# A change to a kernel

A Trainium2 kernel in raw Bass. Each change is traced through the code before it is run; then its result is given, and at the end why.

## The inputs

From the reference program:

~~~python
kernel_name = 'mk_recurrent_d1_jaxref_r8_f075e5'
~~~

The reference program's inputs, by name, type and shape:

~~~text
L0_attn_x: float32 [2, 1024, 128]
L0_attn_W_in: float32 [384, 128]
L0_attn_conv_w: float32 [192, 4]
L0_attn_conv_b: float32 [192]
L0_attn_W_gates: float32 [384, 192]
L0_attn_b_gates: float32 [384]
L0_attn_forget_base: float32 [192]
L0_attn_W_out: float32 [128, 192]
L0_ffn_Wqkv: float32 [6, 128, 3072]
L0_ffn_q_scale: float32 [6, 64]
L0_ffn_k_scale: float32 [6, 64]
L0_ffn_Wo: float32 [6, 1024, 128]
L0_ffn_ln_g: float32 [6, 128]
L0_ffn_ln_b: float32 [6, 128]
L0_ffn_W1: float32 [6, 128, 682]
L0_ffn_b1: float32 [6, 682]
L0_ffn_W2: float32 [6, 341, 128]
L0_ffn_b2: float32 [6, 128]
~~~

## The kernel

This version passes the check below. Parts that the changes do not touch are left out, as marked.

~~~python
import math
from contextlib import ExitStack
import numpy as np
import concourse.bass as bass
# ... lines 5 to 10 stand in the diff
P = 128
B, SEQ, DIM = 2, 1024, 128
TILES = SEQ // P
HIDDEN, CONV_K = 192, 4
HID_LO, HID_HI = P, HIDDEN - P
DEPTH, HEADS, DH, WINDOW = 6, 16, 64, 32
INNER = HEADS * DH
HP = HEADS // 2
# ... lines 19 to 21 left out
MASKED = -1e30
LN_EPS = 1e-5
NORM_FLOOR_SQ = 1e-24
STEPS = DEPTH * TILES
LOOP = 6
DRAIN = 5
COLS = 512
SM_G, SM_B, SM_B2, SM_VAL, SM_GATE = 0, 1, 2, 3, 6
SMALL = 9
def valid(step):
    return not isinstance(step, int) or 0 <= step < STEPS
def valid(step):
    return not isinstance(step, int) or 0 <= step < STEPS
# ... lines 35 to 66 left out
def fill(order, i, what):
# ... lines 68 to 70 left out
    full = order(LOOP)
# ... lines 72 to 75 left out
def build(nc, a):
    with ExitStack() as ctx:
        def sb(name, shape, dt=F32):
            return ctx.enter_context(nc.sbuf_tensor(name, shape, dt))
        def sem(name):
            return ctx.enter_context(nc.semaphore(name))
        x = sb("x", [P, B, 1 + SEQ])
        xmid = sb("xmid", [P, B, 1 + SEQ])
# ... lines 84 to 91 left out
def recurrent_branch(nc, a, x, branch, ident, eps_col, s_const, w):
    with ExitStack() as ctx:
        def sb(name, shape, dt=F32):
            return ctx.enter_context(nc.sbuf_tensor(name, shape, dt))
        def sem(name):
            return ctx.enter_context(nc.semaphore(name))
# ... lines 98 to 130 left out
        s_xh, s_conv, s_f, s_i, s_al, s_a2, s_be, s_g = (sem("r_xh"), sem("r_conv"), sem("r_forget"), sem("r_input"),
                                                         sem("r_alpha"), sem("r_alpha_sq"), sem("r_beta"), sem("r_gate"))
        s_dr, s_h = sem("r_drive"), sem("r_h")
        s_out = sem("r_branch")
# ... lines 135 to 141 left out
        with nc.Block() as block:
            @block.sync
            def _(sp):
# ... lines 145 to 157 left out
                sp.dma_start(w.rot[:, :, :], a["rot"]).then_inc(w.consts, 16)
                sp.dma_start(w.scales[:, :, :].rearrange("p l d -> p (l d)"), a["scales"].partition_broadcast(P)).then_inc(w.consts, 16)
                sp.dma_start(w.mask[:, :, :], a["mask"]).then_inc(w.consts, 16)
                sp.dma_start(w.first[:, :, :], a["first"]).then_inc(w.consts, 16)
                w.load_first(sp)
            @block.gpsimd
            def _(pool):
                nc.gpsimd.memset(eps_col[:, :], LN_EPS).then_inc(s_set, 1)
                nc.gpsimd.memset(one_col[:, :], 1e-6).then_inc(s_set, 1)
                nc.gpsimd.memset(xh[:, :, 0:CONV_K - 1], 0.0).then_inc(s_set, 1)
                nc.gpsimd.memset(x[:, :, 0:1], 0.0).then_inc(s_set, 1)
# ... lines 169 to 174 stand in the diff
                for t in range(NT):
                    dve.wait_ge(s_x[t // PART], 16)
                    v.bn_stats(stats[:, t, :], xt[:, t, :]).then_inc(s_st, 1)
# ... lines 178 to 181 left out
                v.tensor_scalar(ve[:, :], mv[:, :, 1], LN_EPS, None, ALU.add).then_inc(s_ve, 1)
                dve.wait_ge(s_y0, 1)
                v.tensor_tensor(nw[:, :], rstd[:, :], rstd[:, :], ALU.mult).then_inc(s_nw, 1)
                dve.wait_ge(s_nw, 1)
                v.tensor_tensor(nw[:, :], nw[:, :], ve[:, :], ALU.mult).then_inc(s_nw, 1)
                dve.wait_ge(s_nw, 2)
                v.tensor_scalar(nw[:, :], nw[:, :], -0.5, 1.5, ALU.mult, ALU.add).then_inc(s_nw, 1)
                dve.wait_ge(s_nw, 3)
                v.tensor_tensor(rstd[:, :], rstd[:, :], nw[:, :], ALU.mult).then_inc(s_nw, 1)
                dve.wait_ge(s_nw, 4)
                for t in range(NT):
                    v.tensor_scalar(xt[:, t, :], xt[:, t, :], mv[:, t, 0:1], rstd[:, t:t + 1],
                                    ALU.subtract, ALU.mult).then_inc(s_xn, 1)
# ... lines 195 to 255 left out
            def _(act):
# ... lines 257 to 291 left out
            def _(pe):
                mm = nc.tensor.matmul
# ... lines 294 to 308 left out
                def from_y(c0, b):
                    hi = slice(HID_HI * b, HID_HI * (b + 1))
                    for half in range(2):
                        cols = slice(half * COLS, (half + 1) * COLS)
# ... lines 313 to 329 left out
                for b in range(B):
                    pe.wait_ge(s_i, 3)
                    pe.wait_ge(s_h, 4 + 2 * b)
                    hi = slice(HID_HI * b, HID_HI * (b + 1))
                    for half in range(2):
                        cols = slice(half * COLS, (half + 1) * COLS)
                        mm(ps[:, 2 * b + half, :], wo_lo[:, :], gate[:, b, cols], start=True, stop=False)
                        m = mm(ps[:, 2 * b + half, :], wo_hi[hi, :], gate[hi, 2, cols], start=False, stop=True)
# ... lines 338 to 340 left out
def layer_tiles(nc, ctx, a, xmid):
    def sb(name, shape, dt=F32):
        return ctx.enter_context(nc.sbuf_tensor(name, shape, dt))
    def sem(name):
        return ctx.enter_context(nc.semaphore(name))
# ... lines 346 to 352 stand in the diff
    w.ln_gb = sb("ln_gb", [P, SM_B2])
    w.b2 = sb("b2", [P, 2])
# ... lines 355 to 362 stand in the diff
    w.v_own = per_stream("v_own", [P, INNER])
    w.v_back = per_stream("v_back", [P, INNER])
    w.qbd = sb("qbd", [P, HP, 4, 2, WINDOW])
# ... lines 366 to 377 stand in the diff
        sp.dma_start(w.ln_gb[:, :], a["small"][l, :, 0:SM_B2]).then_inc(w.gb_in, 16)
    def load_w1(sp, l):
        sp.dma_start(w.w1[:, :], a["W1"][l, :, :]).then_inc(w.w1_in, 16)
    def load_b1(sp, l):
        sp.dma_start(w.b1[:, :], a["small"][l, :, SM_VAL:SMALL]).then_inc(w.w1_in, 16)
    def load_w2(sp, l):
        sp.dma_start(w.w2[:, 0:2, :], a["W2"][l, 0:2 * P, :].rearrange("(c p) n -> p c n", p=P)).then_inc(w.w2_in, 16)
        sp.dma_start(w.w2[0:FF - 2 * P, 2, :], a["W2"][l, 2 * P:FF, :]).then_inc(w.w2_in, 16)
# ... lines 386 to 399 stand in the diff
            g.memset(w.v_own[b][:, :], 0.0)
            g.memset(w.v_back[b][:, :], 0.0)
        g.memset(w.qbd[:, :, :, :, :], 0.0)
        g.memset(w.pbd[:, :, :, :, :, :], 0.0)
        g.memset(xmid[:, :, 0:1], 0.0)
        g.memset(w.ones[:, :], 1.0)
# ... lines 406 to 412 stand in the diff
        def sb(name, shape, dt=F32):
            return ctx.enter_context(nc.sbuf_tensor(name, shape, dt))
        def sem(name):
# ... lines 416 to 425 stand in the diff
        t2 = sb("t2", [P, 2 * INNER])
        qkr = per_stream("qkr", [P, 2 * INNER])
        v_new = per_stream("v_new", [P, INNER])
        pr = per_stream("pr", [P, HP, 2, 2 * WINDOW])
        rmax, rsum, rrec = (per_stream(n, [P, 2 * HP]) for n in ("rmax", "rsum", "rrec"))
        oT = sb("oT", [P, HP, 2, 2 * WINDOW])
        fx, fc, fsq, fxn, diag = (sb(n, [P, B, P]) for n in ("fx", "fc", "fsq", "fxn", "diag"))
        hid = sb("hid", [P, len(FF_CHUNKS), B, P])
        ps_qn = [ctx.enter_context(nc.psum_tensor(f"ps_qn{i}", [P, COLS], F32)) for i in range(2)]
        ps_tr = [ctx.enter_context(nc.psum_tensor(f"ps_tr{i}", [P, COLS], F32)) for i in range(2)]
        ps_s = ctx.enter_context(nc.psum_tensor("ps_s", [P, HP, 2, 2 * WINDOW], F32))
# ... lines 437 to 451 stand in the diff
        s_full, s_read = sem("scores_filled"), sem("scores_read")
        max_ready, shifted, exp_ready, sum_ready, rec_ready, probs_ready = map(streams, (
            "max_ready", "shifted", "exp_ready", "sum_ready", "rec_ready", "probs_ready"))
        fx_ready, diag_ready, fxn_ready, gel_ready = map(sem, (
            "fx_ready", "diag_ready", "fxn_ready", "gelu_ready"))
        NEWTON = 11
        def layer_of(step):
            return step // TILES
        def cols(step, lead):
# ... lines 461 to 466 stand in the diff
        def wait_fill(eng, sems, order, i, what):
            if exists(order, i, what):
                bank, n = fill(order, i, what)
                eng.wait_ge(sems[bank], n)
        def ring_free(eng, done, bank, count):
# ... lines 472 to 486 stand in the diff
                def move_v(i, b):
                    j = i - 1
                    if not valid(j):
                        return
                    if isinstance(j, int) and j == 0:
                        sp.wait_ge(cleared, 1)
                    else:
                        wait_fill(sp, pv_full, pv_order, i, ("pv", b, 1))
                    sp.dma_start(v_back[b][0:WINDOW, :], v_own[b][P - WINDOW:P, :]).then_inc(v_carried[b], 16)
                    wait_fill(sp, qn_done, qn_order, j, ("qkv", b, 5))
                    sp.dma_start(v_back[b][WINDOW:P, :], v_new[b][0:P - WINDOW, :]).then_inc(v_moved[b], 16)
                    sp.wait_ge(v_carried[b], (j + 1) * 16)
                    sp.dma_start(v_own[b][:, :], v_new[b][:, :]).then_inc(v_moved[b], 16)
                def load_next_wqkv(l):
                    i = l * TILES + TILES - 1
                    wait_fill(sp, qn_full, qn_order, i, ("qkv", 1, 1))
# ... lines 503 to 510 stand in the diff
                    again = 0 < l < DEPTH
                    for b in range(B):
# ... lines 513 to 525 left out
                    if again:
                        wait_fill(sp, qn_full, qn_order, i + 3, ("up", 2))
# ... lines 528 to 548 left out
                    else:
                        move_v(i + TILES - 1, 1)
            @block.tensor
            def _(pe):
                mm, tr = nc.tensor.matmul, nc.tensor.transpose
                def flat(t):
                    return t[:, :, :].rearrange("p b t -> p (b t)")
                def next_bank(i, what):
                    bank, n = fill(qn_order, i, what)
                    ring_free(pe, qn_done, bank, n)
                    return bank
                def qkv(i, b, chunks):
                    if not valid(i):
# ... lines 562 to 572 stand in the diff
                        return
                    pe.wait_ge(probs_ready[b], j + 1)
                    for f in range(2):
                        bank, n = fill(tr_order, i, ("probs", b, f))
                        ring_free(pe, tr_done, bank, n)
                        for m in range(4):
                            last = tr(ps_tr[bank][:, m * P:(m + 1) * P],
                                      pr[b][:, 4 * f + m, :, :].rearrange("p u k -> p (u k)"), ident[:, :])
                        last.then_inc(tr_full[bank], 1)
                def transpose_qk(i, b, k):
# ... lines 583 to 586 left out
                    for f in (2 * k, 2 * k + 1):
                        bank, n = fill(tr_order, i, ("qk", b, f))
                        ring_free(pe, tr_done, bank, n)
                        for m in range(4):
                            last = tr(ps_tr[bank][:, m * P:(m + 1) * P], qkr[b][:, (4 * f + m) * P:(4 * f + m + 1) * P],
                                      ident[:, :])
                        last.then_inc(tr_full[bank], 1)
                def scores(i, b):
# ... lines 595 to 599 left out
                    if b:
                        pe.wait_ge(s_read, 2 * j + 1)
                    else:
                        wait_prev(pe, s_read, 2 * j, j)
                    for hp in range(HP):
                        for u in range(2):
                            for odd in range(2):
                                w = 2 * u + odd
                                last = mm(ps_s[64 * odd:64 * odd + 64, hp, u, :],
# ... lines 609 to 611 left out
                def probs_v(i, b):
# ... lines 613 to 617 left out
                    for f in range(2):
# ... lines 619 to 621 left out
                        for m in range(8):
                            hp, odd = 4 * f + m // 2, m % 2
                            v = (v_own if odd else v_back)[b]
                            for h in range(2):
                                head = 2 * hp + h
                                last = mm(ps_pv[bank][DH * h:DH * (h + 1), m * DH:(m + 1) * DH], v[:, head * DH:(head + 1) * DH],
                                          pbd[:, hp, odd, h, :, :].rearrange("p u q -> p (u q)"), start=True, stop=True)
                        last.then_inc(pv_full[bank], 1)
                def out_projection(i, b):
# ... lines 631 to 635 left out
                    if valid(j):
# ... lines 637 to 639 left out
                        for hp in range(HP):
                            last = mm(ps_pv[bank][:, 0:P], wo[:, hp, :], oT[:, hp, :, :].rearrange("p a c -> p (a c)"),
                                      start=(hp == 0), stop=(hp == HP - 1))
                    if b == 0 and valid(m):
                        pe.wait_ge(w2_in, (layer_of(m) + 1) * 32)
                        wait_fill(pe, qn_done, qn_order, i - 1, ("up", 2))
                        for c, (r, w) in enumerate(FF_CHUNKS):
                            last = mm(ps_pv[bank][:, DOWN], w2[0:w, c, :], hid[0:w, c, :, :].rearrange("p b t -> p (b t)"),
                                      start=(c == 0), stop=(c == len(FF_CHUNKS) - 1))
                    if b == 0 and valid(n):
                        wait_fill(pe, qn_done, qn_order, i, "centre")
                        for s in range(B):
                            last = mm(ps_pv[bank][:, VAR + s:VAR + s + 1], fsq[:, s, :], mean_col[:, :], start=True, stop=True)
                    if b == 0 or not valid(n):
                        last.then_inc(pv_full[bank], 1)
                def ffn_broadcast(i):
# ... lines 656 to 660 left out
                    mm(ps_pv[bank][:, DOWN], ones[:, :], flat(diag), start=True, stop=True).then_inc(pv_full[bank], 1)
                def ffn_centre(i):
# ... lines 663 to 665 left out
                    pe.wait_ge(fx_ready, n + 1)
                    bank = next_bank(i, "centre")
                    mm(ps_qn[bank][:, 0:B * P], centre_w[:, :], flat(fx), start=True, stop=True).then_inc(qn_full[bank], 1)
                def ffn_up(i, c):
# ... lines 670 to 672 left out
                    if c == 0:
                        pe.wait_ge(w1_in, (layer_of(m) + 1) * 32)
                        pe.wait_ge(fxn_ready, m + 1)
                    r, w = FF_CHUNKS[c]
                    bank = next_bank(i, ("up", c))
# ... lines 678 to 684 stand in the diff
                    if b == 0:
                        ffn_centre(i)
                    qkv(i, b, (2, 3))
                    out_projection(i, b)
                    transpose_qk(i, b, 0)
                    if b == 0:
                        qkv(i, b, (4,))
                    else:
                        ffn_up(i, 0)
                    transpose_qk(i, b, 1)
                    if b == 0:
                        qkv(i, b, (5,))
                    else:
                        ffn_up(i, 1)
                    scores(i, b)
                    if b == 1:
                        qkv(i, b, (4, 5))
                        ffn_up(i, 2)
                        ffn_broadcast(i)
                pe.wait_ge(cleared, 1)
                pe.wait_ge(centre_ready, 1)
                steps(pe, half)
            @block.scalar
            def _(act):
# ... lines 709 to 711 left out
                def evac_probs(i, b):
# ... lines 713 to 717 left out
                    for k in range(2):
                        bank, n = fill(tr_order, i, ("probs", b, k))
                        act.wait_ge(tr_full[bank], n)
                        for u in range(2):
                            rows = slice(DH * u, DH * (u + 1))
                            last = f(pbd[rows, 4 * k:4 * k + 4, :, :, u, :].rearrange("p m a h q -> p (m a h) q"),
# ... lines 724 to 753 left out
                def evac_qk(i, b):
# ... lines 755 to 761 left out
                    for k in range(2):
                        bank, n = fill(tr_order, i, ("qk", b, k))
                        act.wait_ge(tr_full[bank], n)
                        for h in range(2):
                            rows = slice(DH * h, DH * (h + 1))
                            last = f(qbd[rows, 4 * k:4 * k + 4, :, h, :],
                                     ps_tr[bank][rows, :].rearrange("p (m w q) -> p m w q", m=4, w=4), ACT.Copy)
                        last.then_inc(tr_done[bank], 1)
                    act.wait_ge(k_carried[b], j + 1)
                    for k in range(2):
                        bank, n = fill(tr_order, i, ("qk", b, 2 + k))
                        act.wait_ge(tr_full[bank], n)
                        f(kT[b][:, 4 * k:4 * k + 4, WINDOW:],
                          ps_tr[bank][:, :].rearrange("p (m t) -> p m t", m=4), ACT.Copy).then_inc(tr_done[bank], 1)
# ... lines 776 to 780 left out
                def ffn_square(i):
# ... lines 782 to 785 left out
                    act.wait_ge(qn_full[bank], k)
# ... lines 787 to 791 left out
                    f(fsq[:, :, :].rearrange("p b t -> p (b t)"), ps_qn[bank][:, 0:B * P], ACT.Square).then_inc(qn_done[bank], 1)
                def ffn_gelu(i, c):
# ... lines 794 to 797 left out
                    act.wait_ge(qn_full[bank], k)
                    if c == 0 and not (isinstance(m, int) and m == 0):
                        wait_fill(act, pv_full, pv_order, i, ("out", 0))
# ... lines 801 to 807 stand in the diff
                    if b == 0:
                        ffn_square(i)
                    evac_qkv(i, b, (2, 3))
                    if b == 0:
# ... lines 812 to 824 stand in the diff
            def _(dve):
                v = nc.vector
                def shift_in(i, b):
                    if not valid(i):
# ... lines 829 to 836 stand in the diff
                    for c in (2, 3):
                        wait_fill(dve, qn_done, qn_order, s, ("qkv", b, c))
                    wait_prev(dve, newton[b], NEWTON * s, s)
                    v.tensor_reduce(ss[b][:, 0:2 * HEADS], sq[b][:, :].rearrange("p (h d) -> p h d", d=DH),
                                    AX.X, ALU.add).then_inc(ss_sum[b], 1)
                def floor(s, b):
                    if not valid(s):
                        return
                    dve.wait_ge(ss_sum[b], s + 1)
                    v.tensor_scalar(ss[b][:, 0:2 * HEADS], ss[b][:, 0:2 * HEADS], NORM_FLOOR_SQ, None,
                                    ALU.max).then_inc(ss_ready[b], 1)
                def sine(s, b, k):
# ... lines 849 to 855 left out
                    for c in (2 * k, 2 * k + 1):
                        wait_fill(dve, qn_done, qn_order, s, ("qkv", b, c))
                    part = slice(k * INNER, (k + 1) * INNER)
                    swapped = qk[b][:, part].rearrange("p (h s d) -> p h s d", s=2, d=DH // 2)[:, :, ::-1, :]
                    v.tensor_tensor(t2[:, part].rearrange("p (h s d) -> p h s d", s=2, d=DH // 2), swapped,
                                    tab[:, 2 * k + 1:2 * k + 2, :].rearrange("p o (s d) -> p o s d", s=2)
                                    .broadcast_to([P, HEADS, 2, DH // 2]), ALU.mult).then_inc(rotated[b], 1)
                def cosine(s, b, k):
# ... lines 864 to 867 left out
                    v.tensor_tensor(src, src, tab[:, 2 * k:2 * k + 1, :].broadcast_to([P, HEADS, DH]),
                                    ALU.mult).then_inc(rotated[b], 1)
                def inverse_root(s, b, n, k):
                    lo = 0 if valid(s) else 2 * HEADS
                    hi = 2 * HEADS + B if b == 0 and valid(n) else 2 * HEADS
# ... lines 873 to 875 left out
                    if k > 0:
                        dve.wait_ge(newton[b], NEWTON * s + k)
                    if k == 0:
                        if valid(s):
                            dve.wait_ge(ss_ready[b], s + 1)
# ... lines 881 to 885 left out
                    elif k == 1:
                        ins = v.tensor_scalar(y.bitcast(I32), y.bitcast(I32), -1.0, float(0x5f3759df), ALU.mult, ALU.add)
                    elif k % 3 == 2:
                        ins = v.tensor_tensor(t, y, y, ALU.mult)
                    elif k % 3 == 0:
                        ins = v.scalar_tensor_tensor(t, t, -0.5, w, ALU.mult, ALU.mult)
                    else:
                        ins = v.scalar_tensor_tensor(y, t, 1.5, y, ALU.add, ALU.mult)
                    ins.then_inc(newton[b], 1)
                def carry_k(i, b):
                    j = i - 1
                    if not valid(j):
# ... lines 898 to 904 stand in the diff
                    dve.wait_ge(s_full, 2 * j + b + 1)
# ... lines 906 to 912 stand in the diff
                    dve.wait_ge(s_read, 2 * j + b + 1)
                    v.tensor_reduce(rmax[b][:, :], pr[b][:, :, :, :].rearrange("p m u k -> p (m u) k"), AX.X,
                                    ALU.max).then_inc(max_ready[b], 1)
                def row_sums(j, b):
# ... lines 917 to 919 left out
                    v.tensor_reduce(rsum[b][:, :], pr[b][:, :, :, :].rearrange("p m u k -> p (m u) k"), AX.X,
                                    ALU.add).then_inc(sum_ready[b], 1)
# ... lines 922 to 931 left out
                def take_out0(i):
# ... lines 933 to 937 left out
                    if valid(n):
                        if not (isinstance(n, int) and n == 0):
                            dve.wait_ge(newton[0], NEWTON * i)
                        last = v.tensor_scalar(ss[0][:, 2 * HEADS:], ps_pv[bank][:, VAR:VAR + B], LN_EPS, None, ALU.add)
                    if valid(j):
                        last = residual(bank, j, 0)
                    if valid(m):
                        dve.wait_ge(b2_in, (layer_of(m) + 1) * 16)
                        last = v.scalar_tensor_tensor(x[:, :, cols(m, 1)],
                                                      ps_pv[bank][:, DOWN].rearrange("p (b t) -> p b t", b=B),
                                                      b2[:, 0:1], xmid[:, :, cols(m, 1)], ALU.add, ALU.add)
                    last.then_inc(pv_done[bank], 1)
                def take_out1(i):
# ... lines 951 to 955 left out
                    if valid(j):
                        last = residual(bank, j, 1)
                    if valid(m):
                        wait_fill(dve, qn_full, qn_order, i - 1, ("up", 2))
                        last = v.tensor_tensor(fxn[:, :, :].rearrange("p b t -> p (b t)"),
                                               fc[:, :, :].rearrange("p b t -> p (b t)"), ps_pv[bank][:, DOWN], ALU.mult)
                    last.then_inc(pv_done[bank], 1)
                    if valid(m):
                        dve.wait_ge(pv_done[bank], k)
                        dve.wait_ge(gb_in, (layer_of(m) + 1) * 16)
                        v.tensor_scalar(fxn[:, :, :], fxn[:, :, :], ln_gb[:, SM_G:SM_G + 1], ln_gb[:, SM_B:SM_B + 1],
                                        ALU.mult, ALU.add).then_inc(fxn_ready, 1)
                def ffn_shift(i):
                    n = i - 3
                    if not valid(n):
                        return
                    for b in range(B):
# ... lines 973 to 980 stand in the diff
                        return
                    dve.wait_ge(newton[0], NEWTON * (i + 1))
                    if not (isinstance(n, int) and n == 0):
                        wait_fill(dve, pv_full, pv_order, i - 1, ("out", 1))
                    for s in range(B):
                        last = v.tensor_scalar(diag[:, s, :], ident[:, :], rinv[0][:, 2 * HEADS + s:2 * HEADS + s + 1], None,
                                               ALU.mult)
                    last.then_inc(diag_ready, 1)
                def ffn_gate(i, c):
# ... lines 990 to 992 left out
                    w = FF_CHUNKS[c][1]
                    bank, k = fill(qn_order, i, ("up", c))
                    dve.wait_ge(gel_ready, 3 * m + c + 1)
# ... lines 996 to 1002 stand in the diff
                    s, j = i - 1, i - 2
                    take_out1(i)
                    carry_k(i, 0)
                    masked(j, 1)
                    ffn_shift(i)
                    maxima(j, 1)
                    sine(s, 1, 0)
                    square_sums(s, 1)
                    cosine(s, 1, 0)
                    floor(s, 1)
                    sine(s, 1, 1)
                    root(0)
                    row_sums(j, 1)
                    root(1)
# ... lines 1017 to 1025 stand in the diff
                    s, j = i, i - 1
                    take_out0(i)
                    carry_k(i, 1)
                    masked(j, 0)
                    maxima(j, 0)
                    sine(s, 0, 0)
                    square_sums(s, 0)
                    cosine(s, 0, 0)
                    floor(s, 0)
                    sine(s, 0, 1)
                    root(0)
                    row_sums(j, 0)
                    root(1)
# ... lines 1039 to 1059 stand in the diff
            def _(pool):
                g = nc.gpsimd
                def tables(i):
# ... lines 1063 to 1065 left out
                    g.tensor_tensor(tab[:, :, :].rearrange("p k d -> p (k d)").unsqueeze(1),
                                    rot[:, at(i), :], scales[:, bass.ds(layer_of(i), 1), :],
                                    ALU.mult).then_inc(tab_ready, 1)
                def add(s, b, k):
# ... lines 1070 to 1074 left out
                    part = slice(k * INNER, (k + 1) * INNER)
                    g.tensor_tensor(qkr[b][:, part], qk[b][:, part], t2[:, part], ALU.add).then_inc(added[b], 1)
                def scale(s, b, k):
                    if not valid(s):
                        return
                    if k == 0:
                        pool.wait_ge(newton[b], NEWTON * (s + 1))
                    pool.wait_ge(added[b], 2 * s + k + 1)
                    part = qkr[b][:, k * INNER:(k + 1) * INNER].rearrange("p (h d) -> p h d", d=DH)
                    g.tensor_tensor(part, part, rinv[b][:, k * HEADS:(k + 1) * HEADS].unsqueeze(2)
                                    .broadcast_to([P, HEADS, DH]), ALU.mult).then_inc(qk_ready[b], 1)
                def less_max(j, b):
# ... lines 1087 to 1089 left out
                    rows = pr[b][:, :, :, :].rearrange("p m u k -> p (m u) k")
                    g.tensor_tensor(rows, rows, rmax[b][:, :].unsqueeze(2).broadcast_to([P, 2 * HP, 2 * WINDOW]),
                                    ALU.subtract).then_inc(shifted[b], 1)
                def scale_probs(j, b):
                    if not valid(j):
                        return
                    pool.wait_ge(rec_ready[b], j + 1)
# ... lines 1097 to 1103 stand in the diff
                    less_max(j, other)
                    add(s, other, 0)
                    scale_probs(j, other)
                    add(s, other, 1)
                    scale(s, other, 0)
                    scale(s, other, 1)
                pool.wait_ge(consts, 64)
                steps(pool, half)
def combine(nc, a, x, branch, ident):
    with ExitStack() as ctx:
        def sem(name):
            return ctx.enter_context(nc.semaphore(name))
# ... lines 1116 to 1120 left out
        xin_in, sig_ready, silu_ready, prod_ready, tr_full, sum_ready, out_sent = map(sem, (
            "c_input", "c_sigmoid", "c_silu", "c_product", "c_transposed", "c_sum", "c_out"))
        QUARTERS = 4
        def quarter(t, q, lead=0):
            return t[:, q // 2, lead + (q % 2) * COLS:lead + (q % 2 + 1) * COLS]
        with nc.Block() as block:
            @block.sync
            def _(sp):
# ... lines 1129 to 1137 left out
            def _(act):
# ... lines 1139 to 1141 left out
            def _(dve):
                v = nc.vector
                def add_input(q):
                    dve.wait_ge(xin_in, 16 * QUARTERS)
                    dve.wait_ge(tr_full, q + 1)
                    v.tensor_tensor(out[:, 4 * q:4 * q + 4, :].rearrange("p t d -> p (t d)"), ps[:, q, :],
                                    xin[:, 4 * q:4 * q + 4, :].rearrange("p t d -> p (t d)"), ALU.add).then_inc(sum_ready, 1)
                for q in range(QUARTERS):
                    dve.wait_ge(sig_ready, q + 1)
                    v.tensor_tensor(quarter(sig, q), quarter(sig, q), quarter(x, q, 1), ALU.mult).then_inc(silu_ready, 1)
                    dve.wait_ge(silu_ready, q + 1)
                    v.tensor_tensor(quarter(sig, q), quarter(sig, q), quarter(branch, q), ALU.mult).then_inc(prod_ready, 1)
# ... lines 1154 to 1157 left out
            def _(pe):
# ... lines 1159 to 1165 left out
def rotary_constants():
    f = np.float32
    half = np.arange(0, DH, 2, dtype=f)
    inv_freq = (f(1.0) / np.power(f(10000.0), half / f(DH))).astype(f)
    t = np.arange(SEQ, dtype=f)
    freqs = (t[:, None] * inv_freq[None, :]).astype(f)
    base = ((half + f(0.4 * DH)) / f(1.4 * DH)).astype(f)
    power = ((t - f(SEQ // 2)) / f(WINDOW // 2)).astype(f)
    scale = np.power(base[None, :], power[:, None]).astype(f)
    cos, sin, inv = np.cos(freqs), np.sin(freqs), (f(1.0) / scale)
    parts = []
    for s in (scale, inv):
        c, n = cos * s, sin * s
        parts += [c, c, -n, n]
# ... lines 1180 to 1195 stand in the diff
    import concourse.bacc as bacc
    from concourse.bass_utils import run_bass_kernel_spmd
    def arr(v):
        return np.ascontiguousarray(v)
    by_channel = np.stack([*np.asarray(L0_attn_conv_w).T, np.asarray(L0_attn_conv_b),
                           *np.asarray(L0_attn_b_gates).reshape(2, HIDDEN), np.asarray(L0_attn_forget_base)], 1)
    rec_par = np.stack([by_channel[0:HID_LO], np.concatenate([by_channel[HID_LO:], by_channel[HID_LO:]])], 1)
    qs, ks = np.asarray(L0_ffn_q_scale), np.asarray(L0_ffn_k_scale)
    swap = np.r_[DH // 2:DH, 0:DH // 2]
    scales = np.concatenate([qs, qs[:, swap], ks, ks[:, swap]], 1).reshape(-1)
    small = np.zeros((DEPTH, P, SMALL), np.float32)
    small[:, :, SM_G], small[:, :, SM_B], small[:, :, SM_B2] = np.asarray(L0_ffn_ln_g), np.asarray(L0_ffn_ln_b), np.asarray(L0_ffn_b2)
    b1 = np.asarray(L0_ffn_b1)
# ... lines 1209 to 1215 stand in the diff
        "w_out_t": arr(np.asarray(L0_attn_W_out).T), "rec_par": arr(rec_par), "Wqkv": arr(L0_ffn_Wqkv), "Wo": arr(L0_ffn_Wo),
        "W1": arr(L0_ffn_W1), "W2": arr(L0_ffn_W2), "scales": arr(scales), "small": small,
        "rot": rotary_constants(), "mask": mask_constants(), "first": first, "ident": np.eye(P, dtype=np.float32),
# ... lines 1219 to 1225 left out
~~~

## The check

Each version is built for the chip and then run in the instruction-level simulator with its race detector on. The run must end, and the outputs must be finite and agree with the reference within bounds. A version can fail by a data race, a semaphore race, a deadlock, NaN or inf, wrong values, a read of memory that it has not written, or a refusal by the build. The simulator fills memory that was never written with NaN and refuses most reads of bytes that still belong to an earlier tile.

## Change 1, to the kernel above

~~~diff
--- before.py
+++ after.py
@@ -5,6 +5,7 @@
 from concourse import mybir
 F32 = mybir.dt.float32
 I32 = mybir.dt.int32
+F32R = mybir.dt.float32r
 ALU = mybir.AluOpType
 ACT = mybir.ActivationFunctionType
 AX = mybir.AxisListType
@@ -169,6 +170,9 @@
                 w.clear(nc.gpsimd)
                 pool.wait_ge(s_const, 16)
                 nc.gpsimd.tensor_scalar(w.centre_w[:, :], ident[:, :], -1.0 / DIM, None, ALU.add).then_inc(w.centre_ready, 1)
+                for part in range(3):
+                    w.split_high(nc.gpsimd.tensor_copy, pool, 0, part)
+                    w.split_low(nc.gpsimd, pool, 0, part)
             @block.vector
             def _(dve):
                 v = nc.vector
@@ -346,7 +350,8 @@
     def per_stream(name, shape):
         return [sb(f"{name}{b}", shape) for b in range(B)]
     w = LayerTiles()
-    w.wqkv = sb("wqkv", [P, 3 * INNER])
+    w.w_raw = sb("w_raw", [P, INNER])
+    w.w_hi, w.w_lo = sb("w_hi", [P, 3 * INNER], F32R), sb("w_lo", [P, 3 * INNER], F32R)
     w.wo = sb("wo", [P, HP, DIM])
     w.w1 = sb("w1", [P, 2 * FF])
     w.w2 = sb("w2", [P, len(FF_CHUNKS), DIM])
@@ -355,8 +360,8 @@
     w.b1 = sb("b1", [P, SMALL - SM_VAL])
     w.rot = sb("rot", [P, TILES, 4 * DH])
     w.scales = sb("scales", [P, DEPTH, 4 * DH])
-    w.mask = sb("mask", [P, TILES, P])
-    w.first = sb("first", [P, TILES, WINDOW])
+    w.mask = sb("mask", [P, 2, P])
+    w.first = sb("first", [P, 2, WINDOW])
     w.centre_w = sb("centre_w", [P, P])
     w.mean_col = sb("mean_col", [P, 1])
     w.ones = sb("ones", [P, P])
@@ -366,12 +371,20 @@
     w.kT = per_stream("kT", [P, HP, WINDOW + P])
     w.pbd = sb("pbd", [P, HP, 2, 2, 2, WINDOW])
     w.consts, w.cleared, w.centre_ready = sem("consts_loaded"), sem("cleared"), sem("centre_w_ready")
-    w.wqkv_in = [sem(f"w{n}_loaded") for n in "qkv"]
+    w.wqkv_in, w.hi_ready, w.lo_ready = [[sem(f"w{n}_{what}") for n in "qkv"] for what in ("loaded", "high", "low")]
     w.wo_in, w.gb_in, w.w1_in, w.w2_in, w.b2_in = map(sem, (
         "wo_loaded", "ln_gb_loaded", "w1_loaded", "w2_loaded", "b2_loaded"))
     def load_wqkv(sp, l, part):
         c = slice(part * INNER, (part + 1) * INNER)
-        sp.dma_start(w.wqkv[:, c], a["Wqkv"][l, :, c]).then_inc(w.wqkv_in[part], 16)
+        sp.dma_start(w.w_raw[:, :], a["Wqkv"][l, :, c]).then_inc(w.wqkv_in[part], 16)
+    def split_high(copy, eng, l, part):
+        c = slice(part * INNER, (part + 1) * INNER)
+        eng.wait_ge(w.wqkv_in[part], (l + 1) * 16)
+        copy(w.w_hi[:, c], w.w_raw[:, :]).then_inc(w.hi_ready[part], 1)
+    def split_low(e, eng, l, part):
+        c = slice(part * INNER, (part + 1) * INNER)
+        eng.wait_ge(w.hi_ready[part], l + 1)
+        e.tensor_tensor(w.w_lo[:, c], w.w_raw[:, :], w.w_hi[:, c].bitcast(F32), ALU.subtract).then_inc(w.lo_ready[part], 1)
     def load_wo(sp, l):
         sp.dma_start(w.wo[:, :, :], a["Wo"][l, :, :].rearrange("(c p) n -> p c n", p=P)).then_inc(w.wo_in, 16)
     def load_gb(sp, l):
@@ -386,14 +399,16 @@
     def load_b2(sp, l):
         sp.dma_start(w.b2[:, :], a["small"][l, :, SM_B2:SM_B2 + 2]).then_inc(w.b2_in, 16)
     def load_first(sp):
-        for part in range(3):
-            load_wqkv(sp, 0, part)
+        load_wqkv(sp, 0, 0)
         load_wo(sp, 0)
         load_gb(sp, 0)
         load_w1(sp, 0)
         load_b1(sp, 0)
         load_w2(sp, 0)
         load_b2(sp, 0)
+        for part in (1, 2):
+            sp.wait_ge(w.lo_ready[part - 1], 1)
+            load_wqkv(sp, 0, part)
     def clear(g):
         for b in range(B):
             g.memset(w.kT[b][:, :, :], 0.0)
@@ -406,7 +421,7 @@
         g.memset(w.mean_col[:, :], 1.0 / DIM).then_inc(w.cleared, 1)
     w.load_wqkv, w.load_wo, w.load_gb, w.load_w1, w.load_b1, w.load_w2, w.load_b2 = (
         load_wqkv, load_wo, load_gb, load_w1, load_b1, load_w2, load_b2)
-    w.load_first, w.clear = load_first, clear
+    w.load_first, w.clear, w.split_high, w.split_low = load_first, clear, split_high, split_low
     return w
 def layers(nc, a, x, xmid, ident, w):
     with ExitStack() as ctx:
@@ -416,10 +431,10 @@
             return ctx.enter_context(nc.semaphore(name))
         def per_stream(name, shape):
             return [sb(f"{name}{b}", shape) for b in range(B)]
-        wqkv, wo, w1, w2, ln_gb, b2, b1, rot, scales, mask, first, centre_w, mean_col, ones, v_own, v_back, qbd, kT, pbd = (
-            w.wqkv, w.wo, w.w1, w.w2, w.ln_gb, w.b2, w.b1, w.rot, w.scales, w.mask, w.first, w.centre_w, w.mean_col, w.ones, w.v_own, w.v_back, w.qbd, w.kT, w.pbd)
+        w_hi, w_lo, wo, w1, w2, ln_gb, b2, b1, rot, scales, mask, first, centre_w, mean_col, ones, v_own, v_back, qbd, kT, pbd = (
+            w.w_hi, w.w_lo, w.wo, w.w1, w.w2, w.ln_gb, w.b2, w.b1, w.rot, w.scales, w.mask, w.first, w.centre_w, w.mean_col, w.ones, w.v_own, w.v_back, w.qbd, w.kT, w.pbd)
         tab = sb("tab", [P, 4, DH])
-        xs = per_stream("xs", [P, P])
+        xs_hi, xs_lo = ([sb(f"xs_{n}{b}", [P, P], F32R) for b in range(B)] for n in ("hi", "lo"))
         qk = per_stream("qk", [P, 2 * INNER])
         sq = per_stream("sq", [P, 2 * INNER])
         ss, rinv, newt = (per_stream(n, [P, 2 * HEADS + B]) for n in ("ss", "rinv", "newt"))
@@ -437,15 +452,15 @@
         ps_pv = [ctx.enter_context(nc.psum_tensor(f"ps_pv{i}", [P, COLS], F32)) for i in range(2)]
         DOWN = slice(P, P + B * P)
         VAR = P + B * P
-        consts, cleared, centre_ready, wqkv_in, wo_in, gb_in, w1_in, w2_in, b2_in = (
-            w.consts, w.cleared, w.centre_ready, w.wqkv_in, w.wo_in, w.gb_in, w.w1_in, w.w2_in, w.b2_in)
+        consts, cleared, centre_ready, lo_ready, wo_in, gb_in, w1_in, w2_in, b2_in = (
+            w.consts, w.cleared, w.centre_ready, w.lo_ready, w.wo_in, w.gb_in, w.w1_in, w.w2_in, w.b2_in)
         qn_full, qn_done = [[sem(f"qn_{n}{i}") for i in range(2)] for n in ("filled", "evacuated")]
         tr_full, tr_done = [[sem(f"tr_{n}{i}") for i in range(2)] for n in ("filled", "evacuated")]
         pv_full, pv_done = [[sem(f"pv_{n}{i}") for i in range(2)] for n in ("filled", "evacuated")]
         def streams(name):
             return [sem(f"{name}{b}") for b in range(B)]
         tab_ready = sem("tab_ready")
-        xs_ready, ss_sum, ss_ready, newton = map(streams, ("xs_ready", "ss_sum", "ss_ready", "newton"))
+        xs_high, xs_ready, ss_sum, ss_ready, newton = map(streams, ("xs_high", "xs_ready", "ss_sum", "ss_ready", "newton"))
         rotated, added, qk_ready = map(streams, ("rotated", "added", "qk_ready"))
         v_carried, v_moved = map(streams, ("v_carried", "v_moved"))
         k_carried = streams("k_carried")
@@ -461,6 +476,8 @@
             return bass.ds((step % TILES) * P + lead, P)
         def at(step):
             return bass.ds(step % TILES, 1)
+        def later(step):
+            return bass.ds((step % TILES + TILES - 1) // TILES, 1)
         def wait_prev(eng, semaphore, value, step):
             if not (isinstance(step, int) and step == 0):
                 eng.wait_ge(semaphore, value)
@@ -472,15 +489,25 @@
             if not (isinstance(count, int) and count == 1):
                 eng.wait_ge(done[bank], count - 1)
         def steps(eng, half):
-            for i in range(LOOP):
-                half(i, 0)
-                half(i, 1)
-            with eng.Fori(LOOP, STEPS) as i:
-                half(i, 0)
-                half(i, 1)
+            def change(i):
+                half(i, 0, None)
+                half(i, 1, layer_of(i + 1))
+                half(i + 1, 0, layer_of(i + 1))
+                half(i + 1, 1, None)
+            def plain(i):
+                half(i, 0, None)
+                half(i, 1, None)
+            for i in range(TILES - 1):
+                plain(i)
+            change(TILES - 1)
+            with eng.Fori(TILES + 1, STEPS - TILES, TILES) as i0:
+                with eng.Fori(i0, i0 + TILES - 2) as i:
+                    plain(i)
+                change(i0 + TILES - 2)
+            with eng.Fori(STEPS - TILES + 1, STEPS) as i:
+                plain(i)
             for i in range(STEPS, STEPS + DRAIN):
-                half(i, 0)
-                half(i, 1)
+                plain(i)
         with nc.Block() as block:
             @block.sync
             def _(sp):
@@ -503,8 +530,10 @@
                     w.load_wqkv(sp, l + 1, 0)
                     move_v(i, 1)
                     wait_fill(sp, qn_full, qn_order, i, ("qkv", 1, 3))
+                    sp.wait_ge(lo_ready[0], l + 2)
                     w.load_wqkv(sp, l + 1, 1)
                     wait_fill(sp, qn_full, qn_order, i, ("qkv", 1, 5))
+                    sp.wait_ge(lo_ready[1], l + 2)
                     w.load_wqkv(sp, l + 1, 2)
                 for l in range(DEPTH + 1):
                     i = l * TILES
@@ -562,11 +591,13 @@
                         return
                     if 0 in chunks:
                         pe.wait_ge(xs_ready[b], i + 1)
-                    pe.wait_ge(wqkv_in[chunks[0] // 2], (layer_of(i) + 1) * 16)
+                    pe.wait_ge(lo_ready[chunks[0] // 2], layer_of(i) + 1)
                     for c in chunks:
                         bank = next_bank(i, ("qkv", b, c))
-                        mm(ps_qn[bank][:, :], xs[b][:, :], wqkv[:, c * COLS:(c + 1) * COLS],
-                           start=True, stop=True).then_inc(qn_full[bank], 1)
+                        part = slice(c * COLS, (c + 1) * COLS)
+                        mm(ps_qn[bank][:, :], xs_hi[b][:, :], w_hi[:, part], start=True, stop=False)
+                        mm(ps_qn[bank][:, :], xs_hi[b][:, :], w_lo[:, part], start=False, stop=False)
+                        mm(ps_qn[bank][:, :], xs_lo[b][:, :], w_hi[:, part], start=False, stop=True).then_inc(qn_full[bank], 1)
                 def transpose_probs(i, b):
                     j = i - 2
                     if not valid(j):
@@ -678,7 +709,7 @@
                     mm(ps_qn[bank][0:w, 0:B * P], w1[:, r:r + w], flat(fxn), start=True, stop=True)
                     mm(ps_qn[bank][0:w, B * P:2 * B * P], w1[:, FF + r:FF + r + w], flat(fxn),
                        start=True, stop=True).then_inc(qn_full[bank], 1)
-                def half(i, b):
+                def half(i, b, change):
                     transpose_probs(i, b)
                     qkv(i, b, (0, 1))
                     probs_v(i, b)
@@ -801,7 +832,7 @@
                     w = FF_CHUNKS[c][1]
                     f(hid[0:w, c, :, :].rearrange("p b t -> p (b t)"), ps_qn[bank][0:w, B * P:2 * B * P], ACT.Gelu,
                       bias=b1[0:w, len(FF_CHUNKS) + c:len(FF_CHUNKS) + c + 1], scale=1.0).then_inc(gel_ready, 1)
-                def half(i, b):
+                def half(i, b, change):
                     evac_probs(i, b)
                     evac_qkv(i, b, (0, 1))
                     evac_pv(i, b)
@@ -812,13 +843,21 @@
                         exps(i - 2, 1)
                     else:
                         exps(i - 1, 0)
+                    if b == 1 and change is not None:
+                        w.split_high(round_weights, act, change, 0)
                     evac_qk(i, b)
+                    if b == 0 and change is not None:
+                        w.split_high(round_weights, act, change, 2)
                     if b == 1:
                         ffn_gelu(i, 0)
                         ffn_gelu(i, 1)
                     evac_qkv(i, b, (4, 5))
                     if b == 1:
                         ffn_gelu(i, 2)
+                    if b == 1 and change is not None:
+                        w.split_high(round_weights, act, change, 1)
+                def round_weights(out, weights):
+                    return f(out, weights, ACT.Copy)
                 act.wait_ge(cleared, 1)
                 steps(act, half)
             @block.vector
@@ -829,8 +868,16 @@
                         return
                     if not (isinstance(i, int) and i == 0):
                         wait_fill(dve, qn_full, qn_order, i - 1, ("qkv", b, 5))
-                    v.tensor_copy(xs[b][0:64, :], x[0:64, b, cols(i, 1)])
-                    v.tensor_copy(xs[b][64:P, :], x[64:P, b, cols(i, 0)]).then_inc(xs_ready[b], 1)
+                    v.tensor_scalar(xs_hi[b][0:64, :], x[0:64, b, cols(i, 1)], 1.0, None, ALU.mult)
+                    v.tensor_scalar(xs_hi[b][64:P, :], x[64:P, b, cols(i, 0)], 1.0, None, ALU.mult).then_inc(xs_high[b], 1)
+                def shift_in_low(i, b):
+                    if not valid(i):
+                        return
+                    dve.wait_ge(xs_high[b], i + 1)
+                    for rows, lead in ((slice(0, 64), 1), (slice(64, P), 0)):
+                        last = v.tensor_tensor(xs_lo[b][rows, :], x[rows, b, cols(i, lead)], xs_hi[b][rows, :].bitcast(F32),
+                                               ALU.subtract)
+                    last.then_inc(xs_ready[b], 1)
                 def square_sums(s, b):
                     if not valid(s):
                         return
@@ -898,7 +945,7 @@
                         return
                     wait_prev(dve, s_full, 2 * j + b - 1, j)
                     v.tensor_tensor(kT[b][:, :, 0:WINDOW], kT[b][:, :, P:P + WINDOW],
-                                    first[:, at(j), :].broadcast_to([P, HP, WINDOW]), ALU.mult).then_inc(k_carried[b], 1)
+                                    first[:, later(j), :].broadcast_to([P, HP, WINDOW]), ALU.mult).then_inc(k_carried[b], 1)
                 def masked(j, b):
                     if not valid(j):
                         return
@@ -906,7 +953,7 @@
                     wait_fill(dve, tr_full, tr_order, j + 1, ("probs", b, 1))
                     flat = pr[b][:, :, :, :].rearrange("p m u k -> p m (u k)")
                     v.tensor_tensor(flat, ps_s[:, :, :, :].rearrange("p m u k -> p m (u k)"),
-                                    mask[:, at(j), :].broadcast_to([P, HP, P]), ALU.add).then_inc(s_read, 1)
+                                    mask[:, later(j), :].broadcast_to([P, HP, P]), ALU.add).then_inc(s_read, 1)
                 def maxima(j, b):
                     if not valid(j):
                         return
@@ -973,8 +1020,8 @@
                         wait_fill(dve, pv_done, pv_order, i - 1, ("out", b))
                     if not (isinstance(n, int) and n == 0):
                         wait_fill(dve, qn_full, qn_order, i - 1, "centre")
-                    v.tensor_copy(fx[0:64, :, :], xmid[0:64, :, cols(n, 1)])
-                    v.tensor_copy(fx[64:P, :, :], xmid[64:P, :, cols(n, 0)]).then_inc(fx_ready, 1)
+                    v.tensor_scalar(fx[0:64, :, :], xmid[0:64, :, cols(n, 1)], 1.0, None, ALU.mult)
+                    v.tensor_scalar(fx[64:P, :, :], xmid[64:P, :, cols(n, 0)], 1.0, None, ALU.mult).then_inc(fx_ready, 1)
                 def ffn_diag(i):
                     n = i - 3
                     if not valid(n):
@@ -996,7 +1043,7 @@
                     gel = hid[0:w, c, :, :].rearrange("p b t -> p (b t)")
                     v.scalar_tensor_tensor(gel, ps_qn[bank][0:w, 0:B * P], b1[0:w, c:c + 1], gel,
                                            ALU.add, ALU.mult).then_inc(qn_done[bank], 1)
-                def half0(i):
+                def half0(i, change):
                     def root(*ks):
                         for k in ks:
                             inverse_root(i - 1, 1, None, k)
@@ -1017,9 +1064,13 @@
                     row_recips(j, 1)
                     root(2)
                     cosine(s, 1, 1)
+                    if change is not None:
+                        w.split_low(v, dve, change, 2)
                     shift_in(i, 1)
-                    root(*range(3, NEWTON))
-                def half1(i):
+                    root(3, 4)
+                    shift_in_low(i, 1)
+                    root(*range(5, NEWTON))
+                def half1(i, change):
                     def root(*ks):
                         for k in ks:
                             inverse_root(i, 0, i - 3, k)
@@ -1039,21 +1090,27 @@
                     row_recips(j, 0)
                     root(2)
                     cosine(s, 0, 1)
+                    if change is not None:
+                        w.split_low(v, dve, change, 0)
                     shift_in(i + 1, 0)
                     root(3)
                     ffn_gate(i, 0)
                     root(4)
                     ffn_gate(i, 1)
+                    shift_in_low(i + 1, 0)
                     root(*range(5, NEWTON))
                     ffn_diag(i)
                     ffn_gate(i, 2)
-                def half(i, b):
+                    if change is not None:
+                        w.split_low(v, dve, change, 1)
+                def half(i, b, change):
                     if b:
-                        half1(i)
+                        half1(i, change)
                     else:
-                        half0(i)
+                        half0(i, change)
                 dve.wait_ge(consts, 64)
                 shift_in(0, 0)
+                shift_in_low(0, 0)
                 steps(dve, half)
                 wait_fill(dve, pv_done, pv_order, STEPS + DRAIN - 1, ("out", 0))
             @block.gpsimd
@@ -1097,7 +1154,7 @@
                     rows = pr[b][:, :, :, :].rearrange("p m u k -> p (m u) k")
                     g.tensor_tensor(rows, rows, rrec[b][:, :].unsqueeze(2).broadcast_to([P, 2 * HP, 2 * WINDOW]),
                                     ALU.mult).then_inc(probs_ready[b], 1)
-                def half(i, b):
+                def half(i, b, change):
                     s, j, other = (i, i - 1, 0) if b else (i - 1, i - 2, 1)
                     if b:
                         tables(i)
@@ -1180,16 +1237,16 @@
     tab = np.concatenate(parts, 1).astype(f)
     return np.ascontiguousarray(tab.reshape(TILES, P, 4 * DH).transpose(1, 0, 2))
 def mask_constants():
-    m = np.full((2, 2, WINDOW, TILES, 2, 2 * WINDOW), MASKED, np.float32)
+    m = np.full((2, 2, WINDOW, 2, 2, 2 * WINDOW), MASKED, np.float32)
     q = np.arange(WINDOW)[:, None]
     k = np.arange(2 * WINDOW)[None, :]
     ok = (k >= q) & (k <= q + WINDOW)
     for par in range(2):
-        for t in range(TILES):
+        for t in range(2):
             for u in range(2):
                 valid = ok & ((k >= WINDOW) if t == 0 and u == 0 and par == 0 else True)
                 m[par, :, :, t, u, :] = np.where(valid, 0.0, MASKED)
-    return m.reshape(P, TILES, P)
+    return m.reshape(P, 2, P)
 def kernel(L0_attn_x, L0_attn_W_in, L0_attn_conv_w, L0_attn_conv_b, L0_attn_W_gates, L0_attn_b_gates,
            L0_attn_forget_base, L0_attn_W_out, L0_ffn_Wqkv, L0_ffn_q_scale, L0_ffn_k_scale, L0_ffn_Wo, L0_ffn_ln_g,
            L0_ffn_ln_b, L0_ffn_W1, L0_ffn_b1, L0_ffn_W2, L0_ffn_b2):
@@ -1209,7 +1266,7 @@
     for c, (r, m) in enumerate(FF_CHUNKS):
         small[:, 0:m, SM_VAL + c] = b1[:, r:r + m]
         small[:, 0:m, SM_GATE + c] = b1[:, FF + r:FF + r + m]
-    first = np.ones((P, TILES, WINDOW), np.float32)
+    first = np.ones((P, 2, WINDOW), np.float32)
     first[:, 0, :] = 0.0
     arrays = {
         "x": arr(L0_attn_x), "w_in_t": arr(np.asarray(L0_attn_W_in).T), "w_gates_t": arr(np.asarray(L0_attn_W_gates).T),
~~~

### Trace

1. The hunks in order.
 - `F32R` is added.
 - Pool in the recurrent block splits layer 0 in three parts.
 - `wqkv` becomes one raw part `w_raw` [P,1024] plus `w_hi` and `w_lo` [P,3072] in F32R.
 - `mask` and `first` shrink from 8 to 2 entries.
 - Semaphores `hi_ready` and `lo_ready` (three each) are added, with `split_high` and `split_low`.
 - `load_first` loads parts 1 and 2 behind `lo_ready`.
 - `xs` becomes `xs_hi`/`xs_lo`, with a new semaphore `xs_high`.
 - `later(step)` is added.
 - `steps` is restructured into static steps, nested loops and `change`.
 - SP waits on `lo_ready` before loading parts 1 and 2.
 - PE `qkv` waits on `lo_ready` and issues three matmuls per chunk.
 - ACT `half` gains three `split_high` calls, and DVE gains three `split_low` calls and `shift_in_low`.
 - `fx` copies become a multiply by 1.0.
 - The host constants shrink to match.

2. Loop coverage. `for i in range(TILES - 1)` gives 0..6, and `change(7)` runs 7 and 8. `Fori(9, 40, 8)` gives i0 = 9, 17, 25, 33. For i0 = 9 the inner loop runs 9..14 and `change(15)` runs 15 and 16. For i0 = 33 it runs 33..38, then 39 and 40. `Fori(41, 48)` finishes the layer, and 48..52 drain. Every step occurs once and in order. The change argument is `layer_of(i + 1)`: 1 at i = 7 and 5 at i = 39. Five changes suit six layers.

3. Constants. `later(step)` is (step % 8 + 7) // 8, so 0 gives 0, 1 gives 1 and 7 gives 14 // 8 = 1. The old mask differed only at t == 0, and `first[:, 0, :] = 0.0` likewise. The shapes [P,2,P] and [P,2,WINDOW] match on host and chip. These are equivalent.

4. Layer 0 split. Is `w_raw` overwritten while it is read? SP loads part 0, and Pool waits `wqkv_in[0] >= 16`, copies to `w_hi` and increments `hi_ready[0]`. `split_low` waits on that and increments `lo_ready[0]` on completion. SP loads part 1 only after `sp.wait_ge(w.lo_ready[part - 1], 1)`. Pool therefore needs only loads that SP can issue in turn. Both operands of the subtract are in SBUF and Pool touches no PSUM, so the placement is legal.

5. New PE arithmetic. The start flags are True, False, False, with stop on the third and all three into one bank, so `first_mm` clears once and the other two add. The sum is hi*hi + hi*lo + lo*hi, and the dropped term lo*lo is small. The moving and stationary operands are both F32R, and the output is 512 fp32, which is one bank. `qn_full` is still incremented once per chunk, so the fill counts hold.

6. `xs` halves. `shift_in(i, b)` waits for `("qkv", b, 5)` of i - 1, the last reader of both `xs_hi[b]` and `xs_lo[b]`. `shift_in_low` waits `xs_high[b] >= i + 1` before reading `xs_hi`, which covers the same-engine read after write the Trainium skill warns of in its VectorE page. PE waits `xs_ready[b] >= i + 1`, now incremented only after the low part. `shift_in_low(0, 0)` is called before `steps`, so step 0 is supplied.

7. Overwriting `w_hi` part 0 at the first layer change, i = 7. SP waits for `("qkv", 1, 1)` of step 7 and then loads layer 1 part 0. The last readers of `w_hi` and `w_lo` columns 0..1023 are exactly those chunks, so the `wqkv_in[0] >= 32` wait on ACT orders the write. The previous reader of `w_raw` was the split of part 2, and PE already waited `lo_ready[2]` for an earlier chunk 4. No race is seen.

8. Part 0 and part 1 progress. On ACT, `half(7, 1, 1)` runs `split_high(…, 0)` before `evac_qk(7, 1)`. It needs only the load, which needs PE past chunk 1 of step 7, so it can run. DVE `half1(7, 1)` runs `split_low` part 0 and sets `lo_ready[0]` to 2. SP then loads part 1 after chunk 3. ACT splits it at the end of `half(7, 1)` and DVE at the end of `half1(7)`, giving `lo_ready[1]` = 2. PE meanwhile ends `half(7, 1)` with old weights for chunks 4 and 5, whose bound is `lo_ready[2] >= 1`. SP loads part 2 after `("qkv", 1, 5)` of step 7 and `lo_ready[1] >= 2`. The raw data for part 2 therefore arrives.

9. Who produces `lo_ready[2]` = 2, and what does that producer need? DVE, in `half0(8, 1)`, runs `split_low` part 2, which waits `hi_ready[2] >= 2`. Its sole producer now is ACT in `half(8, 0, 1)`, in the order `evac_qk(i, b)`, then `if b == 0 and change is not None: w.split_high(round_weights, act, change, 2)`. ACT must first get through `evac_qk(8, 0)`.

10. What does `evac_qk(8, 0)` wait for? Its second loop takes `fill(tr_order, i, ("qk", b, 2 + k))` and waits `tr_full[bank] >= n`, so pieces 2 and 3 of step 8, stream 0 must be filled. PE fills them in `transpose_qk(i, b, 1)`, by `for f in (2 * k, 2 * k + 1)` with k = 1. The index j is i - 1 = 7, a valid step, so the calls are live.

11. Where is that on PE? The printed order in `half(8, 0)` is `qkv(i, b, (2, 3))`, `out_projection`, `transpose_qk(i, b, 0)`, `qkv(i, b, (4,))`, `transpose_qk(i, b, 1)`, `qkv(i, b, (5,))`. The call with (4,) executes `pe.wait_ge(lo_ready[chunks[0] // 2], layer_of(i) + 1)`, that is `lo_ready[2] >= 2`. PE stops there before filling pieces 2 and 3.

12. Closing the ring:
 - PE waits `lo_ready[2] >= 2`.
 - DVE waits `hi_ready[2] >= 2`.
 - ACT waits `tr_full` for a transpose that PE issues only after its wait.

 Could an older fill meet the `tr_full` count? The count includes the fill of piece 2 itself. Pieces 0 and 1 and the probs fills precede it, so the semaphore stays below n. Could TensorE pass its wait? Only LDWEIGHTS is pulled ahead, and matmuls keep program order, so the transpose cannot overtake. Did Pool's layer 0 split leave `hi_ready[2]` at 2? It left 1. The old version waited on `wqkv_in[2]` only, which depends on SP and not on ACT, so this cycle is new.

13. Remaining places. The `fx` multiply by 1.0 keeps values and waits. The other `half` functions accept the extra argument. The lines that define `exists` and the body of `fill` are left out, but neither can make the awaited transpose precede its own issue.

14. Weighing. No race or wrong operand was found in the printed lines up to step 8. The three-engine wait cycle at step 8, the first layer change, holds on every schedule and comes before any output of the layers is complete. The forecast is a hang among PE, DVE and ACT; a build refusal over F32R or the nested loop remains a small alternative.

Verdict before the run: it deadlocks (chance of passing: 4 in 100).

### Result

The version deadlocked.

~~~text
DeadlockException: Deadlock detected!
simulate(): machine quiescent with 20 timeline(s) still parked — deadlock:
  core 0 I-10648: parked on SemWait { wait: SyncWait { sync_type: semaphore, id: 168, ant_name: Some("newton1"), wait_mode: sem_ge_imm, wait_value: Some(88), wait_reg: None }, receive_overhead_ns: 8 }
  core 0 I-3447: parked on SemWait { wait: SyncWait { sync_type: semaphore, id: 112, ant_name: Some("wv_low"), wait_mode: sem_ge_imm, wait_value: Some(2), wait_reg: None }, receive_overhead_ns: 12 }
  core 0 I-605: parked on SemWait { wait: SyncWait { sync_type: semaphore, id: 154, ant_name: Some("pv_filled0"), wait_mode: sem_ge_imm, wait_value: Some(21), wait_reg: None }, receive_overhead_ns: 0 }
  core 0 I-6505: parked on SemWait { wait: SyncWait { sync_type: semaphore, id: 150, ant_name: Some("tr_filled0"), wait_mode: sem_ge_imm, wait_value: Some(43), wait_reg: None }, receive_overhead_ns: 8 }
  core 0 I-8451: parked on SemWait { wait: SyncWait { sync_type: semaphore, id: 109, ant_name: Some("wv_high"), wait_mode: sem_ge_imm, wait_value: Some(2), wait_reg: None }, receive_overhead_ns: 7 }
[cut]
~~~

## Trying a fix

Step 12 found it: PE awaits `wv_low` >= 2, DVE `wv_high` >= 2, ACT `tr_filled0` >= 43, likely piece 2 of step 8. The message, cut, names no engines. Part 2 must be split before `evac_qk`, leaving PE's order alone; parts 0 and 1 are placed safely.

~~~diff
--- before.py
+++ after.py
@@ -846,7 +846,7 @@
                     if b == 1 and change is not None:
                         w.split_high(round_weights, act, change, 0)
-                    evac_qk(i, b)
                     if b == 0 and change is not None:
                         w.split_high(round_weights, act, change, 2)
+                    evac_qk(i, b)
                     if b == 1:
                         ffn_gelu(i, 0)
~~~

ACT then needs only the part 2 load, which follows chunk 5 of step 7 and `lo_ready[1]` >= 2, both reached before PE's wait. DVE already stands at the part 2 split, so `lo_ready[2]` reaches 2 and PE goes on to the transposes. The load still follows the last old reader, so no race is added. Later layers repeat this order; a hidden fault in the nested loops or the F32R sums is the remaining risk. Chance of passing: 88 in 100.

The patched version passed the check.

The pass confirms that the patch cures the wait cycle; no second fault shows in this check, and the patched version was not run on a chip. The call of `load_next_wqkv`, on which the argument for the part 2 load rests, lies in left-out lines; the pass bears it out. The patch also makes the copies of pieces 0 and 1 wait for the part 2 load, which the cycle does not require. "Part 2 must be split before `evac_qk`" is too strong: between its two loops, ahead of the wait for `("qk", b, 2 + k)`, would also break the cycle.

## Why change 1 failed

The deciding rule comes from the code: a wait is safe only if no producer of its count waits, ahead of its increment on its own queue and directly or through other engines, for work that the waiter issues afterwards. Before the change PE's wait on `wqkv_in` counted SP's loads and needed no split on ACT or DVE. The Trainium skill's pages keep ACT and DVE strictly FIFO and matmuls in program order, so a chip would hang too (not run).

The trace in hindsight. The forecast was right, and steps 9 to 12 decided it. Step 10's `j` and the waits at the head of `transpose_qk` and `evac_qk` lie in left-out lines; if the fills alternate between the two banks (`tr_order` is left out too), 80 fills precede PE's `half(8, 0)`, and the 43rd of bank 0 is qk piece 2 of step 8, stream 0. Step 12's words "depends on SP and not on ACT" are too strong: the load waits for chunk 5 of step 7, and PE's `ring_free` waits on `qn_done`, which ACT raises in `ffn_square`, among others. That work comes before PE's wait at step 8, so the cycle is still new. The failing run settles step 14's doubt about a build refusal: the program was built and simulated. The layer 0 split of step 4 and the overwrite of step 7 come before its stop, but that run compared no outputs and did not reach the later layers; the patched version ran to the end, with the race detector on and the outputs within bounds.

To carry over. When work that feeds a consumer's wait is put on another engine's queue, list for each new producer every wait ahead of it on that queue, and check that none needs, directly or through other engines, something that the consumer issues after its wait.
